# Layer-0 input load, layer-norm statistics and normalisation split into five pipelined column chunks across SP, DVE and ACT

A Trainium2 kernel in raw Bass, reviewed for correctness before it was run.

## The reference

~~~python
import numpy as np
import jax
import jax.numpy as jnp
def _softmax(x, axis=-1):
    return jax.nn.softmax(x, axis=axis)
def _gelu(x):
    return jax.nn.gelu(x, approximate=True)
def _silu(x):
    return jax.nn.silu(x)
def _sigmoid(x):
    return jax.nn.sigmoid(x)
def _layernorm(x, axis=-1, eps=1e-05):
    m = jnp.mean(x, axis=axis, keepdims=True)
    v = jnp.var(x, axis=axis, keepdims=True)
    return (x - m) / jnp.sqrt(v + eps)
def _scatter_add(tgt, idx, src, axis=0):
    return tgt.at[idx].add(src)
def _segment_sum(src, seg, n):
    return jax.ops.segment_sum(src, seg, n)
kernel_name = 'mk_gnn_ffn_d1_gnn_r8_6d8924'
def setup_inputs(seed: int=0):
    np.random.seed(seed)
    _w = jnp.asarray
    def _rec_inputs():
        import jax
        import jax.numpy as jnp
        _gk = jax.random.key(seed)
        x = -0.0003713 + 1 * jax.random.normal(jax.random.fold_in(_gk, 1), (6250, 256), jnp.float32)
        src = jax.random.randint(jax.random.fold_in(_gk, 2), (200000,), 0, 6250, jnp.int32)
        dst = jax.random.randint(jax.random.fold_in(_gk, 3), (200000,), 0, 6250, jnp.int32)
        _o = jnp.argsort(dst, stable=True)
        src = src[_o]
        dst = dst[_o]
        edge_type_8 = jax.random.randint(jax.random.fold_in(_gk, 12), (200000,), 0, 8, jnp.int32)
        return (x, src, dst, edge_type_8)
    x, src, dst, edge_type_8 = _rec_inputs()
    def _L0_gnn_setup():
        import jax, jax.numpy as jnp
        import numpy as np
        N, E, D, R, L = (6250, 31250, 256, 8, 3)
        key = jax.random.key(seed)
        k = jax.random.split(key, 7)
        scale = 1.0 / np.sqrt(D)
        x = jax.random.normal(k[0], (N, D), dtype=jnp.float32)
        edge_index = jax.random.randint(k[1], (2, E), 0, N, dtype=jnp.int64)
        edge_type = jax.random.randint(k[2], (E,), 0, R, dtype=jnp.int64)
        W_rel = jax.random.normal(k[3], (L, R, D, D), dtype=jnp.float32) * scale
        W_root = jax.random.normal(k[4], (L, D, D), dtype=jnp.float32) * scale
        bias = jax.random.normal(k[5], (L, D), dtype=jnp.float32) * 0.02
        return {'x': x, 'edge_index': edge_index, 'edge_type': edge_type, 'W_rel': W_rel, 'W_root': W_root, 'bias': bias}
    _L0_gnn_all = _L0_gnn_setup()
    _L0_gnn_in = {k: v for k, v in _L0_gnn_all.items() if k in ('W_rel', 'W_root', 'bias')}
    del _L0_gnn_all
    def _L0_ffn_setup():
        import jax, jax.numpy as jnp
        import numpy as np
        EPS = 1e-08
        key = jax.random.key(seed)
        kx, kw, kb = jax.random.split(key, 3)
        B, S, K, N = (64, 512, 256, 256)
        x = jax.random.normal(kx, (B, S, K), dtype=jnp.float32)
        bound_w = np.sqrt(6.0 / K) / np.sqrt(1.0 + 5.0)
        weight = jax.random.uniform(kw, (N, K), dtype=jnp.float32, minval=-bound_w, maxval=bound_w)
        bound_b = 1.0 / np.sqrt(K)
        bias = jax.random.uniform(kb, (N,), dtype=jnp.float32, minval=-bound_b, maxval=bound_b)
        return {'x': x, 'weight': weight, 'bias': bias}
    _L0_ffn_all = _L0_ffn_setup()
    _L0_ffn_in = {k: v for k, v in _L0_ffn_all.items() if k in ('weight', 'bias')}
    del _L0_ffn_all
    return {'x': x, 'src': src, 'dst': dst, 'edge_type_8': edge_type_8, 'L0_gnn_W_rel': _L0_gnn_in['W_rel'], 'L0_gnn_W_root': _L0_gnn_in['W_root'], 'L0_gnn_bias': _L0_gnn_in['bias'], 'L0_ffn_weight': _L0_ffn_in['weight'], 'L0_ffn_bias': _L0_ffn_in['bias']}
def reference(x, src, dst, edge_type_8, L0_gnn_W_rel, L0_gnn_W_root, L0_gnn_bias, L0_ffn_weight, L0_ffn_bias):
    import jax
    import jax.numpy as jnp
    def _L0_gnn_ref(x, edge_index, edge_type, W_rel, W_root, bias):
        import jax, jax.numpy as jnp
        import numpy as np
        N, E, D, R, L = (6250, 31250, 256, 8, 3)
        src, dst = (edge_index[0], edge_index[1])
        n_layers = W_rel.shape[0]
        for l in range(n_layers):
            xr = jnp.einsum('nd,rde->rne', x, W_rel[l])
            msg = xr[edge_type, src]
            agg = jax.ops.segment_sum(msg, dst, num_segments=x.shape[0])
            x = jax.nn.relu(agg + x @ W_root[l] + bias[l])
        return x
    def _L0_ffn_ref(x, weight, bias):
        import jax, jax.numpy as jnp
        import numpy as np
        EPS = 1e-08
        orig_shape = x.shape
        K = weight.shape[1]
        xf = x.reshape(-1, K)
        log_x = jnp.log(jnp.abs(xf) + EPS)
        x_sign = jnp.sign(xf)
        log_w = jnp.log(jnp.abs(weight) + EPS)
        w_sign = jnp.sign(weight)
        mx = jnp.max(log_x, axis=-1, keepdims=True)
        mw = jnp.max(log_w, axis=-1, keepdims=True)
        acc = jnp.einsum('mk,nk->mn', jnp.exp(log_x - mx), jnp.exp(log_w - mw))
        log_out = jnp.log(acc) + mx + mw.T
        out_sign = jnp.sign(jnp.einsum('mk,nk->mn', x_sign, w_sign))
        out = out_sign * jnp.exp(log_out) + bias
        return out.reshape(orig_shape[:-1] + (weight.shape[0],))
    edge_index = jnp.stack([src, dst])
    x = x + _L0_gnn_ref(_layernorm(x, axis=-1), edge_index, edge_type_8, L0_gnn_W_rel, L0_gnn_W_root, L0_gnn_bias)
    x = x + _L0_ffn_ref(_layernorm(x, axis=-1)[None], L0_ffn_weight, L0_ffn_bias)[0]
    return x
_drawn_inputs = setup_inputs
def setup_inputs(seed=0):
    import zlib
    import numpy as np
    out = dict(_drawn_inputs(seed))
    spreads = {}
    factors = {'L0_gnn_bias': 8.0, 'L0_ffn_bias': 200.0}
    for name, (base, spread) in spreads.items():
        noise = np.random.default_rng([zlib.crc32(name.encode()), seed]).standard_normal(out[name].shape)
        drawn = base * np.exp(spread * noise) if base else spread * noise
        out[name] = jnp.asarray(drawn.astype(out[name].dtype))
    for name, factor in factors.items():
        out[name] = (out[name] * factor).astype(out[name].dtype)
    return out
~~~

## The kernel before

This version passed the check below.

~~~python
from contextlib import ExitStack
import concourse.bass as bass
from concourse import mybir
N, D, E, R, L = 6250, 256, 200000, 8, 3
P = 128
KH = D // P
TILES = -(-N // P)
PAIRS = TILES // 2
LAST_ROWS = N - (TILES - 1) * P
NP_ = TILES * P
CH = 8
GE = CH * P
GROUPS = -(-E // GE)
FULL = E // GE
TAIL = E - FULL * GE
TAIL_P = TAIL // CH
RING = 4
BATCHES = GROUPS // RING
W = 64
W_SHIFT = 6
COLS = NP_ + W
LN_EPS = 1e-5
LOG_EPS = 1e-8
assert TAIL % CH == 0 and GROUPS % RING == 0 and TILES % 2 == 1 and 1 << W_SHIFT == W
def gnn_ffn(nc, x, src, dst, etype, w_rel, w_root, gnn_bias, ffn_w, ffn_b, out):
    fp32, bf16 = mybir.dt.float32, mybir.dt.bfloat16
    i32, u32, i16 = mybir.dt.int32, mybir.dt.uint32, mybir.dt.int16
    ALU = mybir.AluOpType
    ACT = mybir.ActivationFunctionType
    AX = mybir.AxisListType.X
    ds = bass.ds
    tables = [nc.dram_tensor(f"message_table{i}", [NP_ * R, D], fp32, kind="Internal").ap() for i in range(2)]
    span_dram = nc.dram_tensor("group_span", [2, GROUPS], fp32, kind="Internal").ap()
    batch_dram = nc.dram_tensor("tile_batches", [1, TILES], i32, kind="Internal").ap()
    tables_by_node = [table.rearrange("(n r) e -> n (r e)", r=R) for table in tables]
    ctx = ExitStack()
    with ctx:
        def sb(name, shape, dt):
            return ctx.enter_context(nc.sbuf_tensor(name, shape, dt))
        def pb(name, shape, dt=fp32):
            return ctx.enter_context(nc.psum_tensor(name, shape, dt))
        def sem(name):
            return ctx.enter_context(nc.semaphore(name))
        x_sb = sb("x_sb", [P, TILES, D], fp32)
        acc = sb("acc", [P, KH, COLS], fp32)
        wrel_sb = sb("wrel_sb", [P, KH, R * D], fp32)
        wroot_sb = sb("wroot_sb", [P, KH, D], fp32)
        bias_sb = sb("bias_sb", [P, KH], fp32)
        rows = sb("rows", [P, RING * CH * D], fp32)
        stage = sb("stage", [P, 2, R * D], fp32)
        idx_all = sb("idx_all", [P, (GROUPS + RING) * CH], i32)
        dst_all = sb("dst_all", [P, (GROUPS + 1) * CH], i16)
        node_iota = sb("node_iota", [P, COLS], i16)
        idx_ring = sb("idx_ring", [P, RING, CH], u32)
        onehot = sb("onehot", [P, 2, CH, W], fp32)
        xT = sb("xT", [P, 2, KH, P], fp32)
        xn = sb("xn", [P, 2, D], fp32)
        ident = sb("ident", [P, P], fp32)
        ident_bf = sb("ident_bf", [P, P], bf16)
        stats = sb("stats", [P, 2, 6], fp32)
        moments = sb("moments", [P, TILES + 1, 2], fp32)
        tile_moments = sb("tile_moments", [P, 2, 2], fp32)
        eps_col = sb("eps_col", [P, 1], fp32)
        base_row = sb("base_row", [1, GROUPS + 1], i32)
        extra_row = sb("extra_row", [1, GROUPS], i32)
        batch_row = sb("batch_row", [1, TILES + 1], i32)
        wT = sb("wT", [P, KH, D], fp32)
        wsT = sb("wsT", [P, KH, D], bf16)
        fbias_bc = sb("fbias_bc", [P, D], fp32)
        wmax = sb("wmax", [P, 4], fp32)
        spare = stage[:, 1, :]
        x1, mag, osgn = spare[:, 0:D], spare[:, D:2 * D], spare[:, 2 * D:3 * D]
        wmax_bc = spare[:, 5 * D:6 * D]
        magT = spare[:, 3 * D:4 * D].rearrange("p (h n) -> p h n", h=KH)
        sgn = spare[:, 4 * D:4 * D + P].bitcast(bf16)
        sgnT = spare[:, 4 * D + P:5 * D].bitcast(bf16).rearrange("p (h n) -> p h n", h=KH)
        mmax = sb("mmax", [P, 2], fp32)
        CW = GROUPS * CH
        raw = rows[:, :].bitcast(i32)
        src_raw, type_raw, dst_raw = raw[:, 0:CW], raw[:, CW:2 * CW], raw[:, 2 * CW:3 * CW]
        dst_rows = raw[:, 3 * CW:3 * CW + 2 * GE]
        at = 3 * CW + 2 * GE
        span = rows[:, at:at + 4]
        at += 4
        least, greatest = rows[0:1, at:at + GROUPS], rows[0:1, at + GROUPS:at + 2 * GROUPS]
        at += 2 * GROUPS
        least_by_tile = rows[0:TILES, at:at + GROUPS]
        tile_end = rows[0:TILES, at + GROUPS:at + GROUPS + 1]
        need = rows[0:TILES, at + GROUPS + 1:at + GROUPS + 2]
        batch_col = raw[0:TILES, at + GROUPS + 2:at + GROUPS + 3]
        group_no = node_iota[0:TILES, 1:GROUPS + 1]
        w_raw = onehot[:, :, :, :].rearrange("p a c w -> p (a c w)")[:, 0:KH * D].rearrange("p (h k) -> p h k", h=KH)
        w_sgn = spare[:, 3 * D:4 * D].bitcast(bf16).rearrange("p (h k) -> p h k", h=KH)
        ones = x1[:, 0:P]
        diag = mag[:, :].rearrange("p (h n) -> p h n", h=KH)
        banks = [pb(f"bank{i}", [P, 512]) for i in range(8)]
        seg = [banks[i][:, 0:KH * W].rearrange("p (h w) -> p h w", h=KH) for i in range(2)]
        rel = banks[2:6]
        root = banks[6][:, 0:KH * P].rearrange("p (h n) -> p h n", h=KH)
        tr = banks[7][:, 0:D]
        tr_h = tr.rearrange("p (h n) -> p h n", h=KH)
        mag_ps = rel[0][:, 0:D].rearrange("p (h n) -> p h n", h=KH)
        sgn_ps = rel[1][:, :].bitcast(bf16)[:, 0:D].rearrange("p (h n) -> p h n", h=KH)
        lns_ps = rel[2][:, 0:D]
        lns_sign_ps = rel[3][:, 0:D]
        x_loaded = [sem("x_head_loaded"), sem("x_loaded")]
        pads_set = sem("pads_set")
        edges_loaded = sem("edges_loaded")
        tail_loaded = sem("tail_loaded")
        setup = sem("setup")
        dst_rows_loaded = sem("dst_rows_loaded")
        span_ready = sem("span_ready")
        span_stored = sem("span_stored")
        span_loaded = sem("span_loaded")
        span_step = sem("span_step")
        batches_ready = sem("batches_ready")
        batches_stored = sem("batches_stored")
        batches_loaded = sem("batches_loaded")
        pool_ready = sem("pool_ready")
        ident_ready = sem("ident_ready")
        iota_ready = sem("iota_ready")
        weights_loaded = sem("weights_loaded")
        ffn_loaded = sem("ffn_loaded")
        w_ready = sem("w_ready")
        w_transposed = sem("w_transposed")
        w_taken = sem("w_taken")
        stats_ready = sem("stats_ready")
        moments_ready = sem("moments_ready")
        var_ready = sem("var_ready")
        std_ready = sem("std_ready")
        inv_ready = sem("inv_ready")
        xn_ready = sem("xn_ready")
        tr_ready = sem("tr_ready")
        xT_ready = sem("xT_ready")
        root_ready = sem("root_ready")
        root_used = sem("root_used")
        rel_ready = sem("rel_ready")
        rel_used = sem("rel_used")
        table_stored = sem("table_stored")
        gathered = [sem(f"gathered{i}") for i in range(RING)]
        onehot_ready = sem("onehot_ready")
        seg_ready = sem("seg_ready")
        acc_added = sem("acc_added")
        onehot_extra = sem("onehot_extra")
        seg_extra = sem("seg_extra")
        acc_extra = sem("acc_extra")
        group_done = sem("group_done")
        dve_mark, act_mark = sem("dve_mark"), sem("act_mark")
        pool_mark, pe_mark = sem("pool_mark"), sem("pe_mark")
        x1_ready = sem("x1_ready")
        dve_step = sem("dve_step")
        h_ready = sem("h_ready")
        h_transposed = sem("h_transposed")
        z_ready = sem("z_ready")
        mag_ready = sem("mag_ready")
        sgn_ready = sem("sgn_ready")
        mag_transposed = sem("mag_transposed")
        magT_ready = sem("magT_ready")
        sgnT_ready = sem("sgnT_ready")
        lns_ready = sem("lns_ready")
        osgn_ready = sem("osgn_ready")
        out_ready = sem("out_ready")
        out_stored = sem("out_stored")
        XA = 6
        x_full = x[0:(TILES - 1) * P, :].rearrange("(t p) d -> p t d", p=P)
        block = ctx.enter_context(nc.Block())
        @block.sync
        def _(sp):
            def load_weights(l):
                for h in range(KH):
                    sp.dma_start(
                        wrel_sb[:, h, :].rearrange("p (r e) -> p r e", r=R),
                        w_rel[ds(l, 1), :, h * P:(h + 1) * P, :].rearrange("o r p e -> (o p) r e"),
                    ).then_inc(weights_loaded, 16)
                sp.dma_start(wroot_sb[:, :, :],
                             w_root[ds(l, 1), :, :].rearrange("o (h p) e -> (o p) h e", p=P)).then_inc(weights_loaded, 16)
                with nc.allow_non_contiguous_dma(reason="256 bias values, one per partition and half"):
                    sp.dma_start(bias_sb[:, :],
                                 gnn_bias[ds(l, 1), :].rearrange("o (h p) -> (o p) h", p=P)).then_inc(weights_loaded, 16)
            sp.dma_start(x_sb[:, 0:XA, :], x_full[:, 0:XA, :]).then_inc(x_loaded[0], 16)
            load_weights(0)
            sp.wait_ge(pads_set, 1)
            sp.dma_start(x_sb[:, XA:TILES - 1, :], x_full[:, XA:TILES - 1, :]).then_inc(x_loaded[1], 16)
            sp.dma_start(x_sb[0:LAST_ROWS, TILES - 1, :], x[(TILES - 1) * P:N, :]).then_inc(x_loaded[1], 16)
            for to, of in ((src_raw, src), (type_raw, etype), (dst_raw, dst)):
                sp.dma_start(to[:, 0:FULL * CH].rearrange("p (g j) -> p g j", j=CH),
                             of[0:FULL * GE].rearrange("(g p j) -> p g j", p=P, j=CH)).then_inc(edges_loaded, 16)
            sp.dma_start(w_raw, ffn_w.rearrange("(h p) k -> p h k", p=P)).then_inc(ffn_loaded, 16)
            sp.dma_start(fbias_bc[:, :], ffn_b.unsqueeze(0).to_broadcast([P, D])).then_inc(ffn_loaded, 16)
            with sp.Fori(0, L - 1) as layer:
                sp.wait_ge(rel_used, 4 * (TILES * (layer + 1) + 1))
                sp.wait_ge(root_used, TILES * (layer + 1) + 1)
                load_weights(layer + 1)
            with sp.Fori(0, TILES - 1) as t:
                sp.wait_ge(out_ready, t + 1)
                sp.dma_start(out[ds(t * P, P), :],
                             x_sb[:, ds(t, 1), :].rearrange("p o d -> p (o d)")).then_inc(out_stored, 16)
            sp.wait_ge(out_ready, TILES)
            sp.dma_start(out[(TILES - 1) * P:N, :], x_sb[0:LAST_ROWS, TILES - 1, :]).then_inc(out_stored, 16)
            sp.wait_ge(out_stored, 16 * TILES)
        @block.gpsimd
        def _(pool):
            count = [0]
            def step(ins):
                count[0] += 1
                ins.then_inc(setup, 1)
                pool.wait_ge(setup, count[0])
            pad = slice(FULL * CH, CW)
            pool.memset(src_raw[:, pad], 0)
            pool.memset(type_raw[:, pad], 0)
            step(pool.memset(dst_raw[:, pad], -1))
            full = FULL * GE
            for to, of in ((src_raw, src), (type_raw, etype), (dst_raw, dst)):
                pool.dma_start(to[0:TAIL_P, pad],
                               of[full:E].rearrange("(p j) -> p j", j=CH)).then_inc(tail_loaded, 16)
            half = GROUPS // 2
            pool.dma_start(dst_rows[0:half - 1, :],
                           dst[0:(half - 1) * 2 * GE].rearrange("(p e) -> p e", p=half - 1)).then_inc(dst_rows_loaded, 16)
            pool.dma_start(dst_rows[half - 1:half, 0:GE], dst[(FULL - 1) * GE:full].unsqueeze(0)).then_inc(dst_rows_loaded, 16)
            pool.dma_start(dst_rows[half - 1:half, GE:2 * GE], dst[E - GE:E].unsqueeze(0)).then_inc(dst_rows_loaded, 16)
            step(pool.memset(ident[:, :], 1.0))
            step(pool.affine_select(ident[:, :], ident[:, :], pattern=[[1, P]], compare_op=ALU.is_equal,
                                    fill=0.0, base=0, channel_multiplier=-1))
            pool.tensor_copy(ident_bf[:, :], ident[:, :]).then_inc(ident_ready, 1)
            step(pool.iota(node_iota[:, :], pattern=[[1, COLS]], base=0, channel_multiplier=0))
            step(pool.iota(batch_col, pattern=[[0, 1]], base=P, channel_multiplier=P))
            pool.tensor_copy(tile_end, batch_col).then_inc(iota_ready, 1)
            pool.wait_ge(edges_loaded, 16 * 3)
            pool.wait_ge(tail_loaded, 16 * 3)
            step(pool.tensor_scalar(idx_all[:, 0:CW], src_raw, float(R), None, ALU.mult))
            step(pool.tensor_tensor(idx_all[:, 0:CW], idx_all[:, 0:CW], type_raw, ALU.add))
            step(pool.tensor_copy(idx_all[:, CW:], idx_all[:, 0:RING * CH]))
            step(pool.tensor_copy(dst_all[:, 0:CW], dst_raw))
            step(pool.tensor_copy(dst_all[:, CW:CW + CH], dst_raw[:, 0:CH]))
            step(pool.tensor_copy(idx_ring[:, :, :].rearrange("p i j -> p (i j)"), idx_all[:, 0:RING * CH]))
            half = GROUPS // 2
            pool.wait_ge(span_ready, 1)
            for m in range(2):
                pool.dma_start(span_dram[m, :].rearrange("(p a) -> p a", a=2),
                               span[0:half, 2 * m:2 * m + 2]).then_inc(span_stored, 16)
            pool.wait_ge(span_stored, 32)
            pool.dma_start(least, span_dram[0:1, :]).then_inc(span_loaded, 16)
            pool.dma_start(greatest, span_dram[1:2, :]).then_inc(span_loaded, 16)
            pool.dma_start(least_by_tile, span_dram[0:1, :].to_broadcast([TILES, GROUPS])).then_inc(span_loaded, 16)
            step(pool.memset(batch_row[:, 0:1], 0))
            pool.wait_ge(batches_ready, 1)
            pool.dma_start(batch_dram[0, :].unsqueeze(1), batch_col).then_inc(batches_stored, 16)
            pool.wait_ge(batches_stored, 16)
            pool.dma_start(batch_row[:, 1:TILES + 1], batch_dram[0:1, :]).then_inc(batches_loaded, 16)
            pool.wait_ge(batches_loaded, 16)
            pool.sem_inc(pool_ready, 1)
            pool.sem_inc(group_done, RING)
            for layer in range(L):
                pool.wait_ge(table_stored, 16 * (TILES * (layer + 1)))
                pool.sem_inc(pool_mark, 1)
                with pool.Fori(0, BATCHES) as b:
                    for i in range(RING):
                        pool.wait_ge(group_done, layer * GROUPS + b * RING + (i + 1))
                        pool.sem_inc(pool_mark, 1)
                        for j in range(CH):
                            s = (i * CH + j) * D
                            pool.indirect_dma_start(
                                rows[:, s:s + D], None, tables[layer % 2],
                                bass.IndirectOffsetOnAxis(ap=idx_ring[:, i, j:j + 1], axis=0),
                            ).then_inc(gathered[i], 16)
        @block.tensor
        def _(pe):
            def transposes(t, buf, first=False):
                pe.wait_ge(xn_ready, t + 1)
                if not first:
                    pe.wait_ge(xT_ready, t)
                for h in range(KH):
                    last = nc.tensor.transpose(tr_h[:, h, :], xn[:, buf, h * P:(h + 1) * P], ident[:, :])
                last.then_inc(tr_ready, 1)
            def transform(T, buf):
                pe.wait_ge(xT_ready, T + 1)
                pe.wait_ge(root_used, T + 1)
                for eh in range(KH):
                    for kh in range(KH):
                        last = nc.tensor.matmul(root[:, eh, :], wroot_sb[:, kh, eh * P:(eh + 1) * P],
                                                xT[:, buf, kh, :], start=(kh == 0), stop=(kh == KH - 1))
                last.then_inc(root_ready, 1)
                for b in range(4):
                    pe.wait_ge(rel_used, 4 * T + (b + 1))
                    for kh in range(KH):
                        last = nc.tensor.matmul(rel[b][:, :], xT[:, buf, kh, :], wrel_sb[:, kh, b * 512:(b + 1) * 512],
                                                start=(kh == 0), stop=(kh == KH - 1))
                    last.then_inc(rel_ready, 1)
            extras = pe.alloc_register("pe_extras")
            pe.reg_mov(extras, 0)
            def products(i):
                for h in range(KH):
                    for j in range(CH):
                        s = (i * CH + j) * D + h * P
                        last = nc.tensor.matmul(seg[i % 2][:, h, :], rows[:, s:s + P], onehot[:, i % 2, j, :],
                                                start=(j == 0), stop=(j == CH - 1))
                return last
            def batches(layer, t):
                first = pe.value_load(batch_row[0:1, ds(t, 1)], min_val=0, max_val=BATCHES)
                end = pe.value_load(batch_row[0:1, ds(t + 1, 1)], min_val=0, max_val=BATCHES)
                with pe.If(end > first):
                    with pe.Fori(first, end) as b:
                        for i in range(RING):
                            pe.wait_ge(onehot_ready, layer * GROUPS + b * RING + (i + 1))
                            pe.wait_ge(gathered[i], (layer * BATCHES + b + 1) * (16 * CH))
                            products(i).then_inc(seg_ready, 1)
                            more = pe.value_load(extra_row[0:1, ds(b * RING + i, 1)], min_val=0, max_val=N // W)
                            with pe.If(more > 0):
                                with pe.Fori(0, more):
                                    pe.wait_ge(onehot_extra, pe.snap(extras, min_val=0, max_val=1 << 20) + 1)
                                    products(i).then_inc(seg_extra, 1)
                                    pe.reg_add(extras, extras, 1)
            pe.wait_ge(ident_ready, 1)
            pe.wait_ge(weights_loaded, 64)
            transposes(0, 0, first=True)
            with pe.Fori(0, PAIRS) as i:
                transposes(2 * i + 1, 1)
                transform(2 * i, 0)
                transposes(2 * i + 2, 0)
                transform(2 * i + 1, 1)
            transform(TILES - 1, 0)
            pe.wait_ge(w_ready, 1)
            pe.wait_ge(rel_used, 4 * TILES + 4)
            pe.wait_ge(root_used, TILES + 1)
            for m in range(KH):
                for kh in range(KH):
                    nc.tensor.transpose(rel[m][:, kh * P:(kh + 1) * P], w_raw[:, m, kh * P:(kh + 1) * P], ident[:, :])
                    nc.tensor.transpose(rel[2 + m][:, :].bitcast(bf16)[:, kh * P:(kh + 1) * P],
                                        w_sgn[:, m, kh * P:(kh + 1) * P], ident_bf[:, :])
                last = nc.tensor.matmul(root[:, m, :], ones, diag[:, m, :], start=True, stop=True)
            last.then_inc(w_transposed, 1)
            pe.wait_ge(w_taken, 1)
            pe.wait_ge(pool_ready, 1)
            with pe.Fori(0, L - 1) as layer:
                pe.wait_ge(weights_loaded, 64 * (layer + 2))
                pe.sem_inc(pe_mark, 1)
                with pe.Fori(0, TILES) as t:
                    batches(layer, t)
                    transform(TILES * (layer + 1) + t, 0)
            with pe.Fori(0, TILES) as t:
                batches(L - 1, t)
                pe.wait_ge(h_ready, t + 1)
                for h in range(KH):
                    last = nc.tensor.transpose(tr_h[:, h, :], xT[:, 0, h, :], ident[:, :])
                last.then_inc(h_transposed, 1)
                pe.wait_ge(sgn_ready, t + 1)
                for h in range(KH):
                    nc.tensor.transpose(sgn_ps[:, h, :], sgn[:, h * P:(h + 1) * P], ident_bf[:, :])
                pe.wait_ge(mag_ready, t + 1)
                for h in range(KH):
                    last = nc.tensor.transpose(mag_ps[:, h, :], mag[:, h * P:(h + 1) * P], ident[:, :])
                last.then_inc(mag_transposed, 1)
                pe.wait_ge(sgnT_ready, t + 1)
                for h in range(KH):
                    nc.tensor.matmul(lns_sign_ps, sgnT[:, h, :], wsT[:, h, :], start=(h == 0), stop=(h == KH - 1))
                pe.wait_ge(magT_ready, t + 1)
                for h in range(KH):
                    last = nc.tensor.matmul(lns_ps, magT[:, h, :], wT[:, h, :], start=(h == 0), stop=(h == KH - 1))
                last.then_inc(lns_ready, 1)
        @block.scalar
        def _(act):
            def finish(T, t, buf, table=0, serial=False):
                act.wait_ge(root_ready, T + 1)
                act.sem_inc(act_mark, 1)
                for h in range(KH):
                    last = nc.scalar.activation(acc[:, h, ds(t * P, P)], root[:, h, :], ACT.Identity,
                                                bias=bias_sb[:, h:h + 1])
                last.then_inc(root_used, 1)
                if serial:
                    act.wait_ge(table_stored, 16 * T)
                for b in range(4):
                    act.wait_ge(rel_ready, 4 * T + (b + 1))
                    nc.scalar.copy(stage[:, buf, b * 512:(b + 1) * 512], rel[b][:, :]).then_inc(rel_used, 1)
                act.wait_ge(rel_used, 4 * (T + 2))
                act.dma_start(tables_by_node[table][ds(t * P, P), :], stage[:, buf, :]).then_inc(table_stored, 16)
            def deviations(lo, hi):
                return nc.scalar.activation(moments[:, lo:hi, 1:2], moments[:, lo:hi, 1:2], ACT.Sqrt, bias=eps_col[:, :])
            def take(t, buf):
                act.wait_ge(tr_ready, t + 1)
                nc.scalar.copy(xT[:, buf, :, :], tr_h).then_inc(xT_ready, 1)
            act.sem_inc(root_used, 1)
            act.sem_inc(rel_used, 4)
            act.wait_ge(weights_loaded, 64)
            act.wait_ge(pads_set, 2)
            act.wait_ge(var_ready, 1)
            deviations(0, XA).then_inc(std_ready, 1)
            take(0, 0)
            def pair(t, others=None):
                take(t + 1, 1)
                finish(t, t, 0)
                if others:
                    others()
                act.wait_ge(table_stored, 16 * (t + 1))
                take(t + 2, 0)
                finish(t + 1, t + 1, 1)
                act.wait_ge(table_stored, 16 * (t + 2))
            def rest():
                act.wait_ge(var_ready, 2)
                deviations(XA, TILES).then_inc(std_ready, 1)
            for i in range(XA // 2):
                pair(2 * i, rest if i == XA // 2 - 1 else None)
            with act.Fori(XA // 2, PAIRS) as i:
                pair(2 * i)
            finish(TILES - 1, TILES - 1, 0)
            act.wait_ge(w_transposed, 1)
            act.wait_ge(pool_ready, 1)
            act.wait_ge(ffn_loaded, 32)
            for m in range(KH):
                nc.scalar.copy(wT[:, :, m * P:(m + 1) * P], rel[m][:, 0:D].rearrange("p (h n) -> p h n", h=KH))
                nc.scalar.copy(wsT[:, :, m * P:(m + 1) * P],
                               rel[2 + m][:, :].bitcast(bf16)[:, 0:D].rearrange("p (h n) -> p h n", h=KH))
            nc.scalar.copy(wmax_bc.rearrange("p (h n) -> p h n", h=KH), root).then_inc(w_taken, 1)
            def rectified(layer, t):
                end = act.value_load(batch_row[0:1, ds(t + 1, 1)], min_val=0, max_val=BATCHES)
                act.wait_ge(group_done, layer * GROUPS + end * RING + RING)
                act.sem_inc(act_mark, 1)
                return nc.scalar.activation(xT[:, 0, :, :], acc[:, :, ds(t * P, P)], ACT.Relu)
            for layer in range(L - 1):
                act.wait_ge(weights_loaded, 64 * (layer + 2))
                with act.Fori(0, TILES) as t:
                    rectified(layer, t).then_inc(xT_ready, 1)
                    finish(TILES * (layer + 1) + t, t, 0, (layer + 1) % 2, serial=True)
            with act.Fori(0, TILES) as t:
                rectified(L - 1, t).then_inc(h_ready, 1)
                act.wait_ge(var_ready, t + 3)
                deviations(TILES, TILES + 1).then_inc(std_ready, 1)
                act.wait_ge(z_ready, t + 1)
                nc.scalar.activation(sgn, xn[:, 0, :], ACT.Sign).then_inc(sgn_ready, 1)
                act.wait_ge(mag_transposed, t + 1)
                nc.scalar.copy(magT, mag_ps).then_inc(magT_ready, 1)
                act.wait_ge(lns_ready, t + 1)
                nc.scalar.activation(osgn, lns_sign_ps, ACT.Sign).then_inc(osgn_ready, 1)
        @block.vector
        def _(dve):
            def chained(base, k, ins):
                ins.then_inc(dve_step, 1)
                dve.wait_ge(dve_step, base + k)
            def tile_of(t):
                return x_sb[:, ds(t, 1), :].rearrange("p o d -> p (o d)")
            def tile_stats(t, buf):
                nc.vector.bn_stats(stats[:, buf, :], tile_of(t)).then_inc(stats_ready, 1)
                dve.wait_ge(stats_ready, t + 1)
                dve.sem_inc(dve_mark, 1)
                nc.vector.bn_aggr(tile_moments[:, buf, :], stats[:, buf, :]).then_inc(moments_ready, 1)
                dve.wait_ge(moments_ready, t + 1)
                return nc.vector.tensor_copy(moments[:, ds(t, 1), :].rearrange("p o a -> p (o a)"), tile_moments[:, buf, :])
            def inverse(lo, hi):
                return nc.vector.reciprocal(moments[:, lo:hi, 1:2], moments[:, lo:hi, 1:2])
            def norm_tile(t, buf, wait=True):
                if wait:
                    dve.wait_ge(tr_ready, t - 1)
                scalars = moments[:, ds(t, 1), :].rearrange("p o a -> p (o a)")
                nc.vector.tensor_scalar(xn[:, buf, :], tile_of(t), scalars[:, 0:1], scalars[:, 1:2],
                                        ALU.subtract, ALU.mult).then_inc(xn_ready, 1)
            nc.vector.memset(x_sb[:, TILES - 1, :], 0.0).then_inc(pads_set, 1)
            nc.vector.memset(eps_col[:, :], LN_EPS).then_inc(pads_set, 1)
            nc.vector.memset(acc[:, :, NP_:], 0.0)
            dve.wait_ge(x_loaded[0], 16)
            for t in range(XA - 1):
                tile_stats(t, t % 2)
            tile_stats(XA - 1, 1).then_inc(var_ready, 1)
            dve.wait_ge(std_ready, 1)
            inverse(0, XA).then_inc(inv_ready, 1)
            dve.wait_ge(inv_ready, 1)
            norm_tile(0, 0, wait=False)
            norm_tile(1, 1, wait=False)
            for t in range(2, XA):
                norm_tile(t, t % 2)
            dve.wait_ge(x_loaded[1], 32)
            with dve.Fori(XA, TILES - 1) as t:
                tile_stats(t, 0)
            tile_stats(TILES - 1, 0).then_inc(var_ready, 1)
            dve.wait_ge(std_ready, 2)
            inverse(XA, TILES).then_inc(inv_ready, 1)
            dve.wait_ge(inv_ready, 2)
            dve.wait_ge(dst_rows_loaded, 16 * 3)
            by_group = dst_rows[0:GROUPS // 2, :].rearrange("p (a e) -> p a e", a=2)
            nc.vector.tensor_reduce(span[0:GROUPS // 2, 0:2], by_group, axis=AX, op=ALU.min)
            nc.vector.tensor_reduce(span[0:GROUPS // 2, 2:4], by_group, axis=AX, op=ALU.max).then_inc(span_ready, 1)
            MID = PAIRS // 2
            with dve.Fori(XA // 2, MID) as i:
                norm_tile(2 * i, 0)
                norm_tile(2 * i + 1, 1)
            def span_link(k, ins):
                ins.then_inc(span_step, 1)
                dve.wait_ge(span_step, k)
            dve.wait_ge(span_loaded, 16 * 3)
            dve.wait_ge(iota_ready, 1)
            nc.vector.tensor_copy(base_row[:, 0:GROUPS], least)
            nc.vector.tensor_copy(base_row[:, GROUPS:GROUPS + 1], least[:, 0:1])
            span_link(1, nc.vector.tensor_tensor(extra_row[:, :], greatest, least, ALU.subtract))
            span_link(2, nc.vector.tensor_single_scalar(extra_row[:, :], extra_row[:, :], W_SHIFT, ALU.arith_shift_right))
            span_link(3, nc.vector.scalar_tensor_tensor(least_by_tile, least_by_tile, tile_end, group_no, ALU.is_lt, ALU.mult))
            span_link(4, nc.vector.reduce_max(need, least_by_tile, AX))
            span_link(5, nc.vector.tensor_scalar(batch_col, need, float(RING - 1), None, ALU.add))
            nc.vector.tensor_single_scalar(batch_col, batch_col, RING.bit_length() - 1, ALU.arith_shift_right).then_inc(batches_ready, 1)
            with dve.Fori(MID, PAIRS) as i:
                norm_tile(2 * i, 0)
                norm_tile(2 * i + 1, 1)
            norm_tile(TILES - 1, 0)
            base = 0
            dve.wait_ge(ffn_loaded, 32)
            dve.wait_ge(table_stored, 16 * (TILES - 1))
            chained(base, 1, nc.vector.memset(ones, 1.0))
            k = 1
            for h in range(KH):
                chained(base, k + 1, nc.vector.tensor_single_scalar(w_sgn[:, h, :], w_raw[:, h, :], 0.0, ALU.is_lt))
                chained(base, k + 2, nc.vector.scalar_tensor_tensor(w_sgn[:, h, :], w_raw[:, h, :], 0.0, w_sgn[:, h, :], ALU.is_gt, ALU.subtract))
                chained(base, k + 3, nc.vector.scalar_tensor_tensor(mag, w_raw[:, h, :], -1.0, w_raw[:, h, :], ALU.mult, ALU.max))
                chained(base, k + 4, nc.vector.tensor_scalar(w_raw[:, h, :], mag, LOG_EPS, None, ALU.add))
                chained(base, k + 5, nc.vector.reduce_max(wmax[:, h:h + 1], w_raw[:, h, :], AX))
                chained(base, k + 6, nc.vector.reciprocal(wmax[:, 2 + h:3 + h], wmax[:, h:h + 1]))
                chained(base, k + 7, nc.vector.tensor_scalar(w_raw[:, h, :], w_raw[:, h, :], wmax[:, 2 + h:3 + h], None, ALU.mult))
                k += 7
            dve.wait_ge(ident_ready, 1)
            for h in range(KH):
                last = nc.vector.tensor_scalar(diag[:, h, :], ident[:, :], wmax[:, h:h + 1], None, ALU.mult)
            last.then_inc(w_ready, 1)
            base += k
            dve.wait_ge(w_taken, 1)
            dve.wait_ge(pool_ready, 1)
            extras = dve.alloc_register("dve_extras")
            dve.reg_mov(extras, 0)
            def make_onehot(buf, first_node, g):
                return nc.vector.tensor_tensor(
                    onehot[:, buf, :, :],
                    node_iota[:, ds(first_node, W)].unsqueeze(1).to_broadcast([P, CH, W]),
                    dst_all[:, ds(g * CH, CH)].unsqueeze(2).to_broadcast([P, CH, W]), ALU.is_equal)
            def add(buf, first_node):
                cols = acc[:, :, ds(first_node, W)]
                return nc.vector.tensor_tensor(cols, cols, seg[buf], ALU.add)
            def base_of(g):
                return dve.value_load(base_row[0:1, ds(g, 1)], min_val=0, max_val=N - 1)
            def batch(layer, b):
                for i in range(RING):
                    g = b * RING + i
                    q = layer * GROUPS + g
                    make_onehot((i + 1) % 2, base_of(g + 1), g + 1).then_inc(onehot_ready, 1)
                    first = base_of(g)
                    dve.wait_ge(seg_ready, q + 1)
                    add(i % 2, first).then_inc(acc_added, 1)
                    dve.wait_ge(acc_added, q + 1)
                    more = dve.value_load(extra_row[0:1, ds(g, 1)], min_val=0, max_val=N // W)
                    with dve.If(more > 0):
                        with dve.Fori(1, more + 1) as k:
                            node = nc.s_assert_within(first + k * W, 0, N - 1, skip_runtime_bounds_check_because="k * W is at most the span of the group")
                            done = dve.snap(extras, min_val=0, max_val=1 << 20)
                            make_onehot(i % 2, node, g).then_inc(onehot_extra, 1)
                            dve.wait_ge(seg_extra, done + 1)
                            add(i % 2, node).then_inc(acc_extra, 1)
                            dve.wait_ge(acc_extra, done + 1)
                            dve.reg_add(extras, extras, 1)
                    nc.vector.tensor_copy(idx_ring[:, i, :], idx_all[:, ds((g + RING) * CH, CH)]).then_inc(group_done, 1)
            make_onehot(0, base_of(0), 0).then_inc(onehot_ready, 1)
            with dve.Fori(0, L - 1) as layer:
                with dve.Fori(0, BATCHES) as b:
                    batch(layer, b)
            with dve.Fori(0, TILES) as t:
                start = dve.value_load(batch_row[0:1, ds(t, 1)], min_val=0, max_val=BATCHES)
                end = dve.value_load(batch_row[0:1, ds(t + 1, 1)], min_val=0, max_val=BATCHES)
                with dve.If(end > start):
                    with dve.Fori(start, end) as b:
                        batch(L - 1, b)
                c = base + t * 7
                dve.wait_ge(h_transposed, t + 1)
                nc.vector.tensor_tensor(x1, tile_of(t), tr, ALU.add).then_inc(x1_ready, 1)
                dve.wait_ge(x1_ready, t + 1)
                nc.vector.bn_stats(stats[:, 0, :], x1).then_inc(stats_ready, 1)
                dve.wait_ge(stats_ready, TILES + t + 1)
                dve.sem_inc(dve_mark, 1)
                nc.vector.bn_aggr(moments[:, TILES, :], stats[:, 0, :]).then_inc(var_ready, 1)
                dve.wait_ge(std_ready, t + 3)
                inverse(TILES, TILES + 1).then_inc(inv_ready, 1)
                dve.wait_ge(inv_ready, t + 3)
                nc.vector.tensor_scalar(xn[:, 0, :], x1, moments[:, TILES, 0:1], moments[:, TILES, 1:2],
                                        ALU.subtract, ALU.mult).then_inc(z_ready, 1)
                dve.wait_ge(z_ready, t + 1)
                chained(c, 1, nc.vector.scalar_tensor_tensor(mag, xn[:, 0, :], -1.0, xn[:, 0, :], ALU.mult, ALU.max))
                chained(c, 2, nc.vector.tensor_scalar(mag, mag, LOG_EPS, None, ALU.add))
                chained(c, 3, nc.vector.reduce_max(mmax[:, 0:1], mag, AX))
                chained(c, 4, nc.vector.reciprocal(mmax[:, 1:2], mmax[:, 0:1]))
                nc.vector.tensor_scalar(mag, mag, mmax[:, 1:2], None, ALU.mult).then_inc(mag_ready, 1)
                chained(c, 5, nc.vector.tensor_tensor(x1, x1, fbias_bc[:, :], ALU.add))
                dve.wait_ge(mag_transposed, t + 1)
                nc.vector.tensor_copy(sgnT, sgn_ps).then_inc(sgnT_ready, 1)
                dve.wait_ge(lns_ready, t + 1)
                chained(c, 6, nc.vector.scalar_tensor_tensor(mag, lns_ps, mmax[:, 0:1], wmax_bc, ALU.mult, ALU.mult))
                dve.wait_ge(osgn_ready, t + 1)
                chained(c, 7, nc.vector.tensor_tensor(mag, mag, osgn, ALU.mult))
                nc.vector.tensor_tensor(tile_of(t), mag, x1, ALU.add).then_inc(out_ready, 1)
                dve.wait_ge(out_ready, t + 1)
_INS = ["x", "src", "dst", "edge_type_8", "L0_gnn_W_rel", "L0_gnn_W_root", "L0_gnn_bias", "L0_ffn_weight", "L0_ffn_bias"]
_OUTS = [((N, D), "float32")]
def kernel(**inputs):
    import numpy as _np
    import concourse.bacc as _bacc
    from concourse import mybir as _mybir
    from concourse.bass_utils import run_bass_kernel_spmd as _run
    nc = _bacc.Bacc("TRN2", target_bir_lowering=False, num_devices=1)
    arrays, args = {}, []
    for name in _INS:
        a = _np.ascontiguousarray(inputs[name])
        arrays[f"in_{name}_dram"] = a
        args.append(nc.dram_tensor(f"in_{name}_dram", a.shape, _mybir.dt.from_np(a.dtype), kind="ExternalInput").ap())
    for i, (shape, dtype) in enumerate(_OUTS):
        dt = _mybir.dt.from_np(_np.dtype(dtype))
        args.append(nc.dram_tensor(f"out_{i}_dram", shape, dt, kind="ExternalOutput").ap())
    gnn_ffn(nc, *args)
    r = _run(nc, [arrays], core_ids=[0])
    got = tuple(r.results[0][f"out_{i}_dram"] for i in range(len(_OUTS)))
    return got[0]
~~~

## The change

The old start-up loaded and normalised six tiles first, then waited for all the rest of x before computing its statistics in one long block. This version cuts the 49 tiles at 0, 4, 12, 24, 36 and 49, and gives each chunk its own load semaphore. DVE computes the statistics of chunk c+1 right after normalising the first pair of chunk c, and ACT takes that next chunk's square root inside the same pair. TensorE and the table stores should then never wait for a whole-input statistics pass. The group-span reduction and the batch computation move to the ends of chunks 2 and 4.

~~~diff
--- before.py
+++ after.py
@@ -18,8 +18,9 @@
 BATCHES = GROUPS // RING
 W = 64
 W_SHIFT = 6
 COLS = NP_ + W
+X_CHUNKS = [0, 4, 12, 24, 36, TILES]
 LN_EPS = 1e-5
 LOG_EPS = 1e-8
 assert TAIL % CH == 0 and GROUPS % RING == 0 and TILES % 2 == 1 and 1 << W_SHIFT == W
 def gnn_ffn(nc, x, src, dst, etype, w_rel, w_root, gnn_bias, ffn_w, ffn_b, out):
@@ -102,9 +103,9 @@
         mag_ps = rel[0][:, 0:D].rearrange("p (h n) -> p h n", h=KH)
         sgn_ps = rel[1][:, :].bitcast(bf16)[:, 0:D].rearrange("p (h n) -> p h n", h=KH)
         lns_ps = rel[2][:, 0:D]
         lns_sign_ps = rel[3][:, 0:D]
-        x_loaded = [sem("x_head_loaded"), sem("x_loaded")]
+        x_loaded = [sem(f"x_loaded{c}") for c in range(len(X_CHUNKS) - 1)]
         pads_set = sem("pads_set")
         edges_loaded = sem("edges_loaded")
         tail_loaded = sem("tail_loaded")
         setup = sem("setup")
@@ -160,9 +161,9 @@
         lns_ready = sem("lns_ready")
         osgn_ready = sem("osgn_ready")
         out_ready = sem("out_ready")
         out_stored = sem("out_stored")
-        XA = 6
+        chunks = list(zip(X_CHUNKS, X_CHUNKS[1:]))
         x_full = x[0:(TILES - 1) * P, :].rearrange("(t p) d -> p t d", p=P)
         block = ctx.enter_context(nc.Block())
         @block.sync
         def _(sp):
@@ -176,13 +177,17 @@
                              w_root[ds(l, 1), :, :].rearrange("o (h p) e -> (o p) h e", p=P)).then_inc(weights_loaded, 16)
                 with nc.allow_non_contiguous_dma(reason="256 bias values, one per partition and half"):
                     sp.dma_start(bias_sb[:, :],
                                  gnn_bias[ds(l, 1), :].rearrange("o (h p) -> (o p) h", p=P)).then_inc(weights_loaded, 16)
-            sp.dma_start(x_sb[:, 0:XA, :], x_full[:, 0:XA, :]).then_inc(x_loaded[0], 16)
-            load_weights(0)
+            for c, (lo, hi) in enumerate(chunks[:2]):
+                sp.dma_start(x_sb[:, lo:hi, :], x_full[:, lo:hi, :]).then_inc(x_loaded[c], 16)
+                if c == 0:
+                    load_weights(0)
+            for c, (lo, hi) in list(enumerate(chunks))[2:]:
+                end = min(hi, TILES - 1)
+                sp.dma_start(x_sb[:, lo:end, :], x_full[:, lo:end, :]).then_inc(x_loaded[c], 16)
             sp.wait_ge(pads_set, 1)
-            sp.dma_start(x_sb[:, XA:TILES - 1, :], x_full[:, XA:TILES - 1, :]).then_inc(x_loaded[1], 16)
-            sp.dma_start(x_sb[0:LAST_ROWS, TILES - 1, :], x[(TILES - 1) * P:N, :]).then_inc(x_loaded[1], 16)
+            sp.dma_start(x_sb[0:LAST_ROWS, TILES - 1, :], x[(TILES - 1) * P:N, :]).then_inc(x_loaded[-1], 16)
             for to, of in ((src_raw, src), (type_raw, etype), (dst_raw, dst)):
                 sp.dma_start(to[:, 0:FULL * CH].rearrange("p (g j) -> p g j", j=CH),
                              of[0:FULL * GE].rearrange("(g p j) -> p g j", p=P, j=CH)).then_inc(edges_loaded, 16)
             sp.dma_start(w_raw, ffn_w.rearrange("(h p) k -> p h k", p=P)).then_inc(ffn_loaded, 16)
@@ -380,28 +385,29 @@
                 nc.scalar.copy(xT[:, buf, :, :], tr_h).then_inc(xT_ready, 1)
             act.sem_inc(root_used, 1)
             act.sem_inc(rel_used, 4)
             act.wait_ge(weights_loaded, 64)
-            act.wait_ge(pads_set, 2)
-            act.wait_ge(var_ready, 1)
-            deviations(0, XA).then_inc(std_ready, 1)
-            take(0, 0)
-            def pair(t, others=None):
+            def chunk_deviations(c):
+                act.wait_ge(var_ready, c + 1)
+                deviations(*chunks[c]).then_inc(std_ready, 1)
+            def pair(t, ahead=None):
                 take(t + 1, 1)
                 finish(t, t, 0)
-                if others:
-                    others()
+                if ahead is not None:
+                    chunk_deviations(ahead)
                 act.wait_ge(table_stored, 16 * (t + 1))
                 take(t + 2, 0)
                 finish(t + 1, t + 1, 1)
                 act.wait_ge(table_stored, 16 * (t + 2))
-            def rest():
-                act.wait_ge(var_ready, 2)
-                deviations(XA, TILES).then_inc(std_ready, 1)
-            for i in range(XA // 2):
-                pair(2 * i, rest if i == XA // 2 - 1 else None)
-            with act.Fori(XA // 2, PAIRS) as i:
-                pair(2 * i)
+            act.wait_ge(pads_set, 2)
+            chunk_deviations(0)
+            take(0, 0)
+            for c, (lo, hi) in enumerate(chunks):
+                if c + 1 < len(chunks):
+                    pair(lo, ahead=c + 1)
+                    lo += 2
+                with act.Fori(lo // 2, hi // 2) as i:
+                    pair(2 * i)
             finish(TILES - 1, TILES - 1, 0)
             act.wait_ge(w_transposed, 1)
             act.wait_ge(pool_ready, 1)
             act.wait_ge(ffn_loaded, 32)
@@ -421,9 +427,9 @@
                     rectified(layer, t).then_inc(xT_ready, 1)
                     finish(TILES * (layer + 1) + t, t, 0, (layer + 1) % 2, serial=True)
             with act.Fori(0, TILES) as t:
                 rectified(L - 1, t).then_inc(h_ready, 1)
-                act.wait_ge(var_ready, t + 3)
+                act.wait_ge(var_ready, t + (len(chunks) + 1))
                 deviations(TILES, TILES + 1).then_inc(std_ready, 1)
                 act.wait_ge(z_ready, t + 1)
                 nc.scalar.activation(sgn, xn[:, 0, :], ACT.Sign).then_inc(sgn_ready, 1)
                 act.wait_ge(mag_transposed, t + 1)
@@ -454,50 +460,48 @@
                                         ALU.subtract, ALU.mult).then_inc(xn_ready, 1)
             nc.vector.memset(x_sb[:, TILES - 1, :], 0.0).then_inc(pads_set, 1)
             nc.vector.memset(eps_col[:, :], LN_EPS).then_inc(pads_set, 1)
             nc.vector.memset(acc[:, :, NP_:], 0.0)
-            dve.wait_ge(x_loaded[0], 16)
-            for t in range(XA - 1):
-                tile_stats(t, t % 2)
-            tile_stats(XA - 1, 1).then_inc(var_ready, 1)
-            dve.wait_ge(std_ready, 1)
-            inverse(0, XA).then_inc(inv_ready, 1)
-            dve.wait_ge(inv_ready, 1)
-            norm_tile(0, 0, wait=False)
-            norm_tile(1, 1, wait=False)
-            for t in range(2, XA):
-                norm_tile(t, t % 2)
-            dve.wait_ge(x_loaded[1], 32)
-            with dve.Fori(XA, TILES - 1) as t:
-                tile_stats(t, 0)
-            tile_stats(TILES - 1, 0).then_inc(var_ready, 1)
-            dve.wait_ge(std_ready, 2)
-            inverse(XA, TILES).then_inc(inv_ready, 1)
-            dve.wait_ge(inv_ready, 2)
-            dve.wait_ge(dst_rows_loaded, 16 * 3)
-            by_group = dst_rows[0:GROUPS // 2, :].rearrange("p (a e) -> p a e", a=2)
-            nc.vector.tensor_reduce(span[0:GROUPS // 2, 0:2], by_group, axis=AX, op=ALU.min)
-            nc.vector.tensor_reduce(span[0:GROUPS // 2, 2:4], by_group, axis=AX, op=ALU.max).then_inc(span_ready, 1)
-            MID = PAIRS // 2
-            with dve.Fori(XA // 2, MID) as i:
-                norm_tile(2 * i, 0)
-                norm_tile(2 * i + 1, 1)
-            def span_link(k, ins):
-                ins.then_inc(span_step, 1)
-                dve.wait_ge(span_step, k)
-            dve.wait_ge(span_loaded, 16 * 3)
-            dve.wait_ge(iota_ready, 1)
-            nc.vector.tensor_copy(base_row[:, 0:GROUPS], least)
-            nc.vector.tensor_copy(base_row[:, GROUPS:GROUPS + 1], least[:, 0:1])
-            span_link(1, nc.vector.tensor_tensor(extra_row[:, :], greatest, least, ALU.subtract))
-            span_link(2, nc.vector.tensor_single_scalar(extra_row[:, :], extra_row[:, :], W_SHIFT, ALU.arith_shift_right))
-            span_link(3, nc.vector.scalar_tensor_tensor(least_by_tile, least_by_tile, tile_end, group_no, ALU.is_lt, ALU.mult))
-            span_link(4, nc.vector.reduce_max(need, least_by_tile, AX))
-            span_link(5, nc.vector.tensor_scalar(batch_col, need, float(RING - 1), None, ALU.add))
-            nc.vector.tensor_single_scalar(batch_col, batch_col, RING.bit_length() - 1, ALU.arith_shift_right).then_inc(batches_ready, 1)
-            with dve.Fori(MID, PAIRS) as i:
-                norm_tile(2 * i, 0)
-                norm_tile(2 * i + 1, 1)
+            def chunk_stats(c):
+                lo, hi = chunks[c]
+                dve.wait_ge(x_loaded[c], 32 if hi == TILES else 16)
+                with dve.Fori(lo, hi - 1) as t:
+                    tile_stats(t, 0)
+                tile_stats(hi - 1, 0).then_inc(var_ready, 1)
+            def group_spans():
+                dve.wait_ge(dst_rows_loaded, 16 * 3)
+                by_group = dst_rows[0:GROUPS // 2, :].rearrange("p (a e) -> p a e", a=2)
+                nc.vector.tensor_reduce(span[0:GROUPS // 2, 0:2], by_group, axis=AX, op=ALU.min)
+                nc.vector.tensor_reduce(span[0:GROUPS // 2, 2:4], by_group, axis=AX, op=ALU.max).then_inc(span_ready, 1)
+            def passes_and_batches():
+                def span_link(k, ins):
+                    ins.then_inc(span_step, 1)
+                    dve.wait_ge(span_step, k)
+                dve.wait_ge(span_loaded, 16 * 3)
+                dve.wait_ge(iota_ready, 1)
+                nc.vector.tensor_copy(base_row[:, 0:GROUPS], least)
+                nc.vector.tensor_copy(base_row[:, GROUPS:GROUPS + 1], least[:, 0:1])
+                span_link(1, nc.vector.tensor_tensor(extra_row[:, :], greatest, least, ALU.subtract))
+                span_link(2, nc.vector.tensor_single_scalar(extra_row[:, :], extra_row[:, :], W_SHIFT, ALU.arith_shift_right))
+                span_link(3, nc.vector.scalar_tensor_tensor(least_by_tile, least_by_tile, tile_end, group_no, ALU.is_lt, ALU.mult))
+                span_link(4, nc.vector.reduce_max(need, least_by_tile, AX))
+                span_link(5, nc.vector.tensor_scalar(batch_col, need, float(RING - 1), None, ALU.add))
+                nc.vector.tensor_single_scalar(batch_col, batch_col, RING.bit_length() - 1, ALU.arith_shift_right).then_inc(batches_ready, 1)
+            between = {2: group_spans, 4: passes_and_batches}
+            chunk_stats(0)
+            for c, (lo, hi) in enumerate(chunks):
+                dve.wait_ge(std_ready, c + 1)
+                inverse(lo, hi).then_inc(inv_ready, 1)
+                dve.wait_ge(inv_ready, c + 1)
+                for t in range(lo, lo + 2):
+                    norm_tile(t, t % 2, wait=(t >= 2))
+                if c + 1 < len(chunks):
+                    chunk_stats(c + 1)
+                with dve.Fori(lo // 2 + 1, hi // 2) as i:
+                    norm_tile(2 * i, 0)
+                    norm_tile(2 * i + 1, 1)
+                if c in between:
+                    between[c]()
             norm_tile(TILES - 1, 0)
             base = 0
             dve.wait_ge(ffn_loaded, 32)
             dve.wait_ge(table_stored, 16 * (TILES - 1))
@@ -568,11 +572,11 @@
                 nc.vector.bn_stats(stats[:, 0, :], x1).then_inc(stats_ready, 1)
                 dve.wait_ge(stats_ready, TILES + t + 1)
                 dve.sem_inc(dve_mark, 1)
                 nc.vector.bn_aggr(moments[:, TILES, :], stats[:, 0, :]).then_inc(var_ready, 1)
-                dve.wait_ge(std_ready, t + 3)
+                dve.wait_ge(std_ready, t + (len(chunks) + 1))
                 inverse(TILES, TILES + 1).then_inc(inv_ready, 1)
-                dve.wait_ge(inv_ready, t + 3)
+                dve.wait_ge(inv_ready, t + (len(chunks) + 1))
                 nc.vector.tensor_scalar(xn[:, 0, :], x1, moments[:, TILES, 0:1], moments[:, TILES, 1:2],
                                         ALU.subtract, ALU.mult).then_inc(z_ready, 1)
                 dve.wait_ge(z_ready, t + 1)
                 chained(c, 1, nc.vector.scalar_tensor_tensor(mag, xn[:, 0, :], -1.0, xn[:, 0, :], ALU.mult, ALU.max))
~~~

## The check

The check is the build for the chip, then a run in the instruction-level simulator with its race detector on. The run must end, and the outputs must be finite and agree with the reference within bounds. The ways it can end:

A. it passes
B. a data race: two accesses to the same memory (SBUF, PSUM or DRAM) that nothing orders, a PSUM bank conflict among them
C. a semaphore race: a wait that different increments can meet, or an increment or clear that is not ordered with a wait and can change what the wait sees
D. deadlock or hang: instructions wait on each other for ever, whether the build finds the cycle, the simulator stops, or the run times out
E. NaN or inf turns up in an output or on the way
F. wrong values: finite, but they differ from the reference by more than the check allows
G. a read of memory that was never written or still holds another tile's data, or an access out of bounds
H. the build refuses the kernel: no space, an operand or instruction that the hardware rules do not allow, or a check of the builder such as low-precision accumulation
I. the chip stops the program with an error

## The review, before the run

Sizes: TILES = 49, PAIRS = 24, GROUPS = 196, BATCHES = 49. The chunks are (0,4), (4,12), (12,24), (24,36) and (36,49).

**Loads.** Chunks 0 to 3 each get one DMA on their own semaphore, so 16 is the full count. Chunk 4 loads 36:48 through `end = min(hi, TILES - 1)`, and the 106-row tail adds another 16 to `x_loaded[-1]`. DVE waits for `32 if hi == TILES else 16`, so no partial count passes. The tail DMA still follows `sp.wait_ge(pads_set, 1)`, which orders it after the memset of tile 48. The earlier chunk DMAs no longer wait for the pad, but they never touch tile 48.

**Statistics.** `chunk_stats` visits tiles 0..3, 4..11, 12..23, 24..35 and 36..48 in order. The absolute waits `stats_ready >= t + 1` and `moments_ready >= t + 1` therefore still match. All tiles now use buffer 0. `bn_aggr` of the next tile overwrites `tile_moments[:, 0]` only after a wait on `bn_stats`, which was issued behind the previous copy. The old `Fori(XA, TILES - 1)` already relied on this.

**var_ready, std_ready, inv_ready.** Each rises by 5 in the start-up. The last layer then waits for `t + (len(chunks) + 1)` = t + 6 on all three, and its first increment brings each to 6. `stats_ready` at TILES + t + 1 is unchanged and still right.

**moments.** ACT takes the square root of [lo, hi) only after `var_ready` c+1, and DVE inverts only after `std_ready` c+1. While ACT works on chunk c+1, DVE reads chunk c's entries, which are disjoint. DVE starts writing chunk c+2 only after the wait on chunk c+1's `std_ready`. `inv_ready` guards the pointer scalars.

**Normalisation order.** Two static tiles lo and lo+1, then `Fori(lo // 2 + 1, hi // 2)`, give 0–3, 4–11, 12–23, 24–35 and 36–47, with 48 at the end. Every lo is even, so the parity of `xn` is kept. `tr_ready >= t - 1` protects the buffer; in the single-trip loop (1,2) the values are 1 and 2.

**ACT order.** `pair(lo, ahead)` plus the remaining loop covers pairs 0 and 2; 4–10; 12–22; 24–34; 36–46. `pair(46)` takes tile 48, and `finish(48)` follows. The `table_stored` waits inside `pair` are unchanged, so a stage buffer is refilled only after its store.

**Deadlock.** This is the doubtful place.
- ACT in `pair(lo)` blocks on `var_ready` c+2. DVE gets there after normalising lo+1, which needs only `tr_ready` = lo, and after the chunk's load.
- `finish(lo)` needs PE's transposes of lo+1, and that tile is normalised before `chunk_stats(c + 1)`.
- DVE waits on the next `std_ready` only after normalising to hi-1, and ACT produced it back in `pair(lo)`. Case c=3: ACT computes chunk 4 in `pair(24)`; DVE had normalised 24 and 25 and finished the statistics through 48. No cycle.
- `passes_and_batches` delays tile 48 until `span_loaded` is 48. Pool needs only its loads and `span_ready`, raised after chunk 2, so it does not depend on tile 48.

**Aliased scratch.** The span and index data in `rows` are consumed before `pool_ready` and before the first gathers, as before. The write to `ones` in stage buffer 1 still waits for 48 stored tiles, the last of which from that buffer is tile 47.

**Other.** No `XA` or `MID` is left. The semaphore count rises by 3. PSUM use, PE code, shapes and numerics are unchanged.

The DVE chunk loop interleaved with ACT's `ahead` deserves the least trust, but every wait there has an earlier producer.

A 90%, B 3%, C 2%, D 2%, E 0.5%, F 1%, G 0.5%, H 1%, I 0%.

Forecast: A

## The result

The version passed the check.

## Why

The version passed. No run with a part left out is shown, so the orders below are read from the code, and each slip named here is not run.

**Loads.** Every chunk has its own semaphore, and DVE waits for the full count with `dve.wait_ge(x_loaded[c], 32 if hi == TILES else 16)`. Only chunk 4 has two DMAs, tiles 36 to 47 and the 106-row tail. The tail stays behind `sp.wait_ge(pads_set, 1)`, so the memset of tile 48 comes first. The Trainium skill, page "DMA: Bandwidth & Descriptors", says that two DMAs in flight on one semaphore can fill each other's counts. One shared semaphore with waits at multiples of 16 would have left the early waits unsafe.

**Statistics to square root to reciprocal.** ACT waits for `var_ready` c + 1, DVE for `std_ready` c + 1, then `inv_ready` c + 1. DVE begins the statistics of chunk c + 2 only after the square root of chunk c + 1 is signalled. The slices of `moments` in use at one time by the two engines are disjoint.

**Counts carried into the last layer.** The three semaphores stand at 5 after the start-up, so trip t waits for `t + (len(chunks) + 1)`, which is 6 at t = 0. Had the old `t + 3` stayed, every trip would have found its waits already met, since each semaphore stands at t + 5 before trip t adds its own increment. ACT could then have taken the square root of `moments[:, TILES]` before `bn_aggr` wrote it.

**Where the statistics sit.** In chunk 1, DVE's code normalises tiles 4 and 5, then calls `chunk_stats(2)`, then loops over 6 to 11. ACT's `pair(4)` runs `take(5, 1)`, `finish(4, 4, 0)`, `chunk_deviations(2)`, then `take(6, 0)`. ACT's wait for `var_ready` 3 therefore needs only DVE work that precedes the loop.

Suppose the `chunk_stats` call came after the loop. `norm_tile(9, 1)` waits for `tr_ready` 8, the transposes of tile 7. TensorE needs `xT_ready` 7 for those, which is `take(6, 0)`. ACT places that take after its wait for `var_ready`, and DVE would raise it only after the loop. All three engines would stop.

**Normalisation.** The static pair and the loop give 0–3, 4–11, 12–23, 24–35 and 36–47, with 48 last. All chunk starts are even, so no tile is skipped or repeated and buffer parity holds, and `dve.wait_ge(tr_ready, t - 1)` guards each reuse of `xn`. ACT's pairs cover the same tiles.

**Moved span work.** In DVE's code `group_spans` ends chunk 2 and `passes_and_batches` ends chunk 4. Pool waits for `span_ready`, stores and reloads the spans, and raises `span_loaded`; none of that needs tile 48. With the two entries of `between` exchanged, DVE would wait for `span_loaded` ahead of the instruction that raises `span_ready`, while Pool waits for `span_ready`.

**Not settled.** The pass does not show whether the finer split is faster, or whether other chunk boundaries would work. An odd inner boundary would make DVE's code skip one tile and normalise another twice, and would break the buffer parity in ACT's `pair(lo)`.

## On a chip

The pass shows no time on a chip, so the overlap of loads, statistics and normalisation is unmeasured; the page "SBUF — State Buffer" of the Trainium skill gives every DMA a fixed cost of about 2 µs, and x now comes in six DMAs instead of three. The reuse of `tile_moments[:, 0]` by successive tiles rests on the wait on `bn_stats`, which was issued behind the previous copy, together with DVE taking its instructions in order, as the code's loop did before the change; no chip run is shown for either version.

## The review in hindsight

The forecast was right. The deciding step was the deadlock section: it put ACT's wait for `var_ready` c+2 inside `pair(lo)` against DVE's order and noted that DVE "gets there after normalising lo+1, which needs only `tr_ready` = lo". It then checked the opposite direction, DVE's wait for the next `std_ready`, and the delay of tile 48 behind `passes_and_batches`.

The count of 5 start-up increments against `t + (len(chunks) + 1)` closed the other likely fault with numbers.

Among the changed lines left without a word, `act.wait_ge(pads_set, 2)` moved below the new function definitions. It still stands before `chunk_deviations(0)`, so `eps_col` is written before the first square root reads it, and the move is harmless. The deadlock argument was also stated for a general chunk, with one case at c=3. Counting chunk 1 would have shown why the statistics call must precede the loop: without that order the stop comes at tile 9.

## What to carry to other kernels

When a start-up in two parts becomes a pipeline of several chunks, recount every semaphore that later code waits on with an absolute value, because each extra chunk shifts the starting count. Give each load in flight its own semaphore, or wait only for the full sum of the loads that share one. For work done ahead, write out each engine's code order for one middle chunk and check that every wait's producer lies before any wait that depends on the waiter. A short first chunk can hide a cycle that a longer one would show.
